# A change to a kernel

A Trainium2 kernel in Tile for eight cores. Each change is traced through the code before it is run; then its result is given, and at the end why.

## The inputs

From the reference program:

~~~python
kernel_name = 'mk_decoder_preln_d1_seqx_r4_e6a87b'
~~~

The reference program's inputs, by name, type and shape, before any split over the cores:

~~~text
x: bfloat16 [4, 512, 512]
ctx_2048: bfloat16 [4, 512, 512]
L0_attn_Wk: bfloat16 [512, 512]
L0_attn_Wv: bfloat16 [512, 512]
L0_attn_Wr: bfloat16 [512, 512]
L0_attn_Wo: bfloat16 [512, 512]
L0_attn_tm_k: bfloat16 [1, 1, 512]
L0_attn_tm_v: bfloat16 [1, 1, 512]
L0_attn_tm_r: bfloat16 [1, 1, 512]
L0_attn_time_decay: bfloat16 [512]
L0_attn_time_first: bfloat16 [512]
L0_attn_ln_g: bfloat16 [512]
L0_attn_ln_b: bfloat16 [512]
L0_xattn_w: bfloat16 [512]
L0_xattn_u: bfloat16 [512]
L0_ffn_gate_w: bfloat16 [1408, 512]
L0_ffn_up_w: bfloat16 [1408, 512]
L0_ffn_down_w: bfloat16 [512, 1408]
L0_ffn_gate_s: bfloat16 [1408]
L0_ffn_up_s: bfloat16 [1408]
L0_ffn_down_s: bfloat16 [512]
~~~

## The kernel

This version passes the check below. Lines that stand in the diff are not repeated here, as marked.

~~~python
import numpy as np
from concourse import mybir
import concourse.bass as bass
from concourse import masks
A = mybir.AluOpType
F = mybir.ActivationFunctionType
F32 = mybir.dt.float32
# ... lines 8 to 19 stand in the diff
    table = np.zeros((8, P, 4), np.float32)
    for r in range(8):
        odd = float(r % 2)
        table[r, :, 0] = odd
        table[r, :, 1] = 1.0 - odd
        table[r, :, 2] = (odd - 1.0) * BIG
# ... lines 26 to 36 stand in the diff
            return tpp.tile(list(shape), dt, name="tp", tag="tp")
        def st(shape, dt, name, tag=None):
            return sb.tile(list(shape), dt, name=name, tag=tag or shared.get(name, name))
        hsl = [slice(0, H), slice(H, T)]
        def exchange(dst, src):
            with tc.collective(replica_groups=GROUPS, shared_outs=[dst[:]], sems=1) as cc:
                n = cc.remote_dma_broadcast_einops(dst[:], src, remote_sem=cc.sems[0], repeat="R p f -> S p R f")
                cc.wait_inc(cc.sems[0], n, acquire=[dst[:]])
        xt = st([P, 2, 512], BF, "xt")
        xv = ins["x"][0].rearrange("(a p) d -> a p d", p=P)
        wn = {n: st([P, C, 512], BF, "n" + n) for n in ("Wk", "Wv", "Wr", "Wo")}
# ... lines 48 to 68 stand in the diff
            sp.dma_start(out=pr1[4 * i:4 * i + 4, :], in_=ins[n][0].rearrange("a (c p) -> (a c) p", p=P))
        wload("Wk")
# ... lines 71 to 84 stand in the diff
        nhalf = st([P, 1], F32, "nhalf")
        zero = st([P, 1], F32, "zero")
        masks.make_identity(nc, ident[:])
        gp.memset(ones[:], 1.0 / 512.0)
# ... lines 89 to 96 stand in the diff
        mv = st([P, 2, 2], F32, "mv")
        v0 = st([P, 2], F32, "v0")
        rs0 = st([P, 2], F32, "rs0")
        xn = st([P, 2, 512], BF, "xn")
        for a in range(2):
            ve.bn_stats(bst[:, a, :], xt[:, a, :])
            ve.bn_aggr(mv[:, a, :], bst[:, a, :])
            ve.tensor_scalar(v0[:, a:a + 1], mv[:, a, 1:2], EPS, None, A.add)
            gp.tensor_tensor(rs0[:, a:a + 1], v0[:, a:a + 1], nhalf[:], A.pow)
        for a in range(2):
            ve.tensor_scalar(xn[:, a, :], xt[:, a, :], mv[:, a, 0:1], rs0[:, a:a + 1], A.subtract, A.mult)
        ptx = bank([P, C, T], BF)
        def xtrans(a):
            for c in range(C):
                pe.transpose(ptx[:, c, a * P:(a + 1) * P], xn[:, a, c * P:(c + 1) * P], ident[:])
        wt = {n: st([P, C, 512], BF, "t" + n) for n in ("Wk", "Wv", "Wr", "Wo")}
        def wtrans(n, h):
            pt = tp([P, 2, 512], BF)
            for q in range(2):
# ... lines 116 to 122 stand in the diff
        diff = st([P, C, T], BF, "diff")
        tp1 = tp([P, 12], BF)
        pe.transpose(tp1[:], pr1[:], ident[0:12, 0:12])
        tm = st([P, 12], F32, "tm")
        sc.copy(tm[:], tp1[:])
        xtrans(0)
        sc.copy(xs[:, :, 1:H], ptx[:, :, 0:H - 1])
        xtrans(1)
# ... lines 131 to 176 stand in the diff
            ve.tensor_tensor_scan(PL[:, c, :], zero[:, 0:1].to_broadcast([P, T]), kb[:, c, :], -BIG, A.add, A.max)
        mE = st([P, C], F32, "mE")
        mR = st([P, 8, C], F32, "mR")
        nmE = st([P, C], F32, "nmE")
# ... lines 181 to 194 stand in the diff
        junk = st([P, T], BF, "junk")
        for c in range(C):
            sc.activation(f2l[:, c, :], kb[:, c, :], F.Exp, bias=nmE[:, c:c + 1], accum_out=cE[:, 1, c:c + 1])
# ... lines 198 to 205 stand in the diff
            ve.tensor_scalar(PP[:, c, :], PL[:, c, :], mc[:, c:c + 1], None, A.max)
        d2 = st([P, C, T], BF, "d2")
        ve.tensor_tensor(d2[:], kb[:], PP[:], A.subtract)
        ve.tensor_copy(PS1[:, :, 1:T], PP[:, :, 0:T - 1])
        ve.tensor_copy(PS1[:, :, 0], mc[:])
        f2 = st([P, C, T], BF, "f2")
        sc.activation(f2[:], d2[:], F.Exp)
        d1 = st([P, C, T], BF, "d1")
        ve.tensor_tensor(d1[:], PS1[:], PP[:], A.subtract)
        f1 = st([P, C, T], BF, "f1")
        sc.activation(f1[:], d1[:], F.Exp)
        s1 = st([P, C, T], BF, "s1")
# ... lines 218 to 304 stand in the diff
        lnd = st([P, C, T], F32, "lnd")
        rd = st([P, C, T], BF, "rd")
        pden, pnum = [None] * 2, [None] * 2
        def den1(h):
            ve.tensor_tensor(den[:, :, hsl[h]], ea[:, :, hsl[h]], BB[:, :, hsl[h]], A.mult)
            pden[h] = bank()
            for c in range(C):
                pe.matmul(pden[h][:, c, :], ident[:], eb[:, c, hsl[h]], start=True, stop=False)
                pe.matmul(pden[h][:, c, :], ident[:], den[:, c, hsl[h]], start=False, stop=True)
            sc.activation(lnd[:, :, hsl[h]], pden[h][:], F.Ln)
            sc.activation(rd[:, :, hsl[h]], lnd[:, :, hsl[h]], F.Exp, scale=-1.0)
        def num1(h):
            ve.tensor_tensor(num[:, :, hsl[h]], ea[:, :, hsl[h]], AA[:, :, hsl[h]], A.mult)
            pnum[h] = bank()
            for c in range(C):
                pe.matmul(pnum[h][:, c, :], ident[:], ev[:, c, hsl[h]], start=True, stop=False)
                pe.matmul(pnum[h][:, c, :], ident[:], num[:, c, hsl[h]], start=False, stop=True)
        def y1(h):
            ve.tensor_tensor(y[:, :, hsl[h]], pnum[h][:], rd[:, :, hsl[h]], A.mult)
        class Norm:
            def __init__(self, src, name):
                self.src = src
                self.xc = st([P, C, T], BF, "xc" + name)
                self.sq = st([P, C, T], BF, "sq" + name)
                self.lv = st([P, T], F32, "lv" + name)
                self.rs = st([P, 1, T], BF, "rs" + name)
                self.ps = [None, None]
            def mean(self, h):
                self.ps[h] = bank([P, 2, H])
                for c in range(C):
                    pe.matmul(self.ps[h][:, 0, :], ones[:], self.src[:, c, hsl[h]], start=c == 0, stop=c == C - 1)
# ... lines 336 to 411 stand in the diff
        e1 = st([P, C, T], BF, "e1")
        e1v = st([P, C, T], BF, "e1v")
        PS = st([P, C, T + 2], BF, "PS")
        QS = st([P, C, T + 2], BF, "QS")
        gp.memset(PS[:, :, 0:1], 0.0)
        gp.memset(QS[:, :, 0:1], 0.0)
        for c in range(C):
            ve.tensor_reduce(m2E[:, c:c + 1], k2[:, c, :], mybir.AxisListType.X, A.max)
# ... lines 420 to 446 stand in the diff
                                    par[:, 0:1], fac[:, 0, :], A.mult, A.mult)
        dgc = st([P, 2 * C, P], BF, "dgc")
        for i in range(2 * C):
            ve.tensor_scalar(dgc[:, i, :], ident[:], pqc[:, i // C, i % C:i % C + 1], None, A.mult)
        x2 = st([P, C, T], BF, "x2")
        y2 = st([P, C, T], BF, "y2")
        lnd2 = st([P, C, T], F32, "lnd2", "lnd")
        rd2 = st([P, C, T], BF, "rd2")
        for h in range(2):
            s = hsl[h]
            for c in range(C):
                pe.matmul(d2p[h][:, c, :], dgc[:, c, :], G[:, c, s], start=False, stop=c == C - 1)
            sc.activation(lnd2[:, :, s], d2p[h][:], F.Ln)
            sc.activation(rd2[:, :, s], lnd2[:, :, s], F.Exp, scale=-1.0)
        for h in range(2):
            s = hsl[h]
            for c in range(C):
# ... lines 464 to 503 stand in the diff
~~~

## The check

Each version is built for the chip and then run in the instruction-level simulator with its race detector on. The run must end, and the outputs must be finite and agree with the reference within bounds. A version can fail by a data race, a semaphore race, a deadlock, NaN or inf, wrong values, a read of memory that it has not written, or a refusal by the build. The simulator fills memory that was never written with NaN and refuses most reads of bytes that still belong to an earlier tile. Tile gives a tile its slot at its first write; tiles of one tag take their slots in the order in which the code first writes them, while other ready work may be reordered; a deadlock over slots is found when the kernel is built.

## Change 1, to the kernel above

~~~diff
--- before.py
+++ after.py
@@ -8,12 +8,16 @@
 BF = mybir.dt.bfloat16
 GROUPS = [list(range(8))]
 P, C, T, NJ, H = 128, 4, 256, 11, 128
+IS, IH, HS = 176, 88, 64
 EPS = 1e-5
 BIG = 1.0e38
 SHIFT = 20.0
 def input_shard_spec():
     tok = (("core_a", "core_b"), "hbm", None)
-    return {"x": tok, "ctx_2048": tok}
+    every = ("core_a", "core_b", "hbm")
+    return {"x": tok, "ctx_2048": tok, "L0_ffn_gate_w": (every, None), "L0_ffn_up_w": (every, None),
+            "L0_ffn_down_w": (every, None), "L0_ffn_gate_s": (every,), "L0_ffn_up_s": (every,),
+            "L0_ffn_down_s": (every,)}
 def kernel(tc, ins, outs):
     nc = tc.nc
     ve, sc, gp, pe, sp = nc.vector, nc.scalar, nc.gpsimd, nc.tensor, nc.sync
@@ -26,11 +30,10 @@
     table = nc.inline_tensor(table, name="parity_table")
     iota = nc.inline_tensor(np.tile(np.arange(T, dtype=np.float32), (P, 1)), name="step_table")
     with tc.sbuf_pool(name="sb", bufs=1) as sb, \
-            tc.psum_pool(name="bk", bufs=6) as bkp, tc.psum_pool(name="tp", bufs=2) as tpp, \
+            tc.psum_pool(name="bk", bufs=5) as bkp, tc.psum_pool(name="tp", bufs=3) as tpp, \
             tc.manual_schedule():
-        shared = {"or0": "gn", "or1": "un", "y2": "kb", "rd2": "rd", "e1": "d1", "e1v": "d2", "x2": "s1", "z3": "kbu",
-                  "k2": "PL", "xc3": "xc1", "sq3": "sq1",
-                  "hdn": "nWk", "sg": "nWv", "den": "rl", "num": "mn", "y": "f2l", "rw": "xmWk", "v2": "xmWv", "gr": "xn"}
+        shared = {"y2": "kb", "rd2": "rd", "e1": "d1", "e1v": "d2", "x2": "s1", "z3": "kbu",
+                  "k2": "PL", "xc3": "xc1", "sq3": "sq1"}
         def bank(shape=(P, C, H), dt=F32):
             return bkp.tile(list(shape), dt, name="bk", tag="bk")
         def tp(shape, dt):
@@ -48,21 +51,19 @@
         def wload(n):
             sp.dma_start(out=wn[n][:], in_=ins["L0_attn_" + n].rearrange("(m p) d -> p m d", p=P))
         pr1 = st([12, P], BF, "pr1")
-        pr2 = st([46, P], BF, "pr2")
-        row, col = 0, {}
-        names = ("L0_attn_time_first", "L0_attn_ln_g", "L0_attn_ln_b", "L0_xattn_w", "L0_xattn_u",
-                 "L0_ffn_gate_s", "L0_ffn_up_s", "L0_ffn_down_s")
-        pr2_dma = {}
-        for n in names:
-            k = ins[n].shape[0] // P
-            pr2_dma[n] = (row, k)
-            col[n.split("_", 1)[1]] = row
-            row += k
-        def pload(eng, n):
-            r0, k = pr2_dma[n]
-            eng.dma_start(out=pr2[r0:r0 + k, :], in_=ins[n].rearrange("(c p) -> c p", p=P))
+        names = ("L0_attn_time_first", "L0_attn_ln_g", "L0_attn_ln_b", "L0_xattn_w", "L0_xattn_u")
+        pr2 = st([4 * len(names), P], BF, "pr2")
+        pr3 = st([4, IH], BF, "pr3")
+        pr4 = st([1, HS], BF, "pr4")
+        col = {n.split("_", 1)[1]: 4 * i for i, n in enumerate(names)}
+        def pload(eng, i):
+            eng.dma_start(out=pr2[4 * i:4 * i + 4, :], in_=ins[names[i]].rearrange("(c p) -> c p", p=P))
         par = st([P, 4], F32, "par")
         steps = st([P, T], F32, "steps")
+        ct = st([P, 2, 512], BF, "ct")
+        gsn = st([IH, 2, 512], BF, "gsn")
+        usn = st([IH, 2, 512], BF, "usn")
+        dsn = st([HS, NJ * P], BF, "dsn")
         sp.dma_start(out=xt[:, 0, :], in_=xv[0])
         sc.dma_start(out=xt[:, 1, :], in_=xv[1])
         for i, n in enumerate(("L0_attn_tm_k", "L0_attn_tm_v", "L0_attn_tm_r")):
@@ -71,14 +72,11 @@
         wload("Wv")
         pid_a = sc.partition_id()
         sc.dma_start(out=par[:], in_=table[bass.ds(pid_a, 1), :, :].rearrange("a p f -> (a p) f"))
-        for n in names[4:]:
-            pload(sp, n)
+        sp.dma_start(out=pr3[0:2, :], in_=ins["L0_ffn_gate_s"].rearrange("(a p) -> a p", p=IH))
+        sp.dma_start(out=pr3[2:4, :], in_=ins["L0_ffn_up_s"].rearrange("(a p) -> a p", p=IH))
+        sp.dma_start(out=pr4[:], in_=ins["L0_ffn_down_s"].rearrange("(a p) -> a p", p=HS))
         wload("Wr")
         slot = (ve.partition_id() // 2) * 2
-        ct = st([P, 2, 512], BF, "ct")
-        gn = st([P, NJ, 512], BF, "gn")
-        un = st([P, NJ, 512], BF, "un")
-        dn = st([P, C, NJ * P], BF, "dn")
         ident = st([P, P], BF, "ident")
         ones = st([P, P], BF, "ones")
         eps = st([P, 1], F32, "eps")
@@ -89,8 +87,8 @@
         gp.memset(eps[:], EPS)
         gp.memset(nhalf[:], -0.5)
         gp.memset(zero[:], 0.0)
-        for n in names[:4]:
-            pload(gp, n)
+        for i in range(len(names)):
+            pload(gp, i)
         warm = st([P, 1], F32, "warm")
         sc.activation(warm[:], zero[:], F.Exp)
         bst = st([P, 2, 6], F32, "bst")
@@ -116,7 +114,9 @@
                 c = 2 * h + q
                 for m in range(C):
                     pe.transpose(pt[:, q, m * P:(m + 1) * P], wn[n][:, m, c * P:(c + 1) * P], ident[:])
-            sc.copy(wt[n][:, 2 * h:2 * h + 2, :], pt[:])
+            return pt
+        def wevac(n, h, pt, copy):
+            copy(wt[n][:, 2 * h:2 * h + 2, :], pt[:])
         xs = st([P, C, T], BF, "xs")
         hs = st([P, C], BF, "hs")
         hr = st([P, 8, C], BF, "hr")
@@ -131,46 +131,54 @@
         ve.tensor_copy(hs[:], ptx[:, :, T - 1])
         sc.copy(xs[:, :, H:T], ptx[:, :, H - 1:T - 1])
         exchange(hr, hs[:])
-        wtrans("Wk", 0)
-        wtrans("Wk", 1)
-        def mix(i, n, sl):
-            w = xm[n]
-            for c in range(C):
-                ve.tensor_scalar(w[:, c, sl], diff[:, c, sl], tm[:, 4 * i + c:4 * i + c + 1], None, A.mult)
-            ve.tensor_tensor(w[:, :, sl], w[:, :, sl], xs[:, :, sl], A.add)
+        for h in range(2):
+            wevac("Wk", h, wtrans("Wk", h), sc.copy)
+        xm = {n: st([P, C, T], BF, "xm" + n) for n in ("Wk", "Wv", "Wr")}
+        full = slice(0, T)
+        def mixa(i, n, sl):
+            for c in range(C):
+                ve.tensor_scalar(xm[n][:, c, sl], diff[:, c, sl], tm[:, 4 * i + c:4 * i + c + 1], None, A.mult)
+        def mixb(n, sl):
+            ve.tensor_tensor(xm[n][:, :, sl], xm[n][:, :, sl], xs[:, :, sl], A.add)
         def proj(n, h):
             ps = bank()
             for m in range(C):
                 for c in range(C):
                     pe.matmul(ps[:, m, :], wt[n][:, c, m * P:(m + 1) * P], xm[n][:, c, hsl[h]], start=c == 0, stop=c == C - 1)
             return ps
-        xm = {n: st([P, C, T], BF, "xm" + n) for n in ("Wk", "Wv", "Wr")}
-        full = slice(0, T)
         ve.tensor_tensor(diff[:, :, hsl[1]], ptx[:, :, hsl[1]], xs[:, :, hsl[1]], A.subtract)
-        mix(0, "Wk", hsl[1])
+        mixa(0, "Wk", hsl[1])
         ve.tensor_scalar(xs[:, :, 0], hr[:, bass.ds(slot, 1), :].rearrange("p a f -> p (a f)"), par[:, 0:1], None, A.mult)
+        mixb("Wk", hsl[1])
         ve.tensor_tensor(diff[:, :, hsl[0]], ptx[:, :, hsl[0]], xs[:, :, hsl[0]], A.subtract)
-        mix(0, "Wk", hsl[0])
+        mixa(0, "Wk", hsl[0])
+        gp.memset(wn["Wo"][0:1, 0, 0:2], 0.0)
+        gp.memset(gsn[0:1, 0, 0:2], 0.0)
         gp.memset(ct[0:1, 0, 0:2], 0.0)
-        gp.memset(wn["Wo"][0:1, 0, 0:2], 0.0)
+        wload("Wo")
+        sp.dma_start(out=gsn[:], in_=ins["L0_ffn_gate_w"].rearrange("(a p) d -> p a d", p=IH))
+        sp.dma_start(out=usn[:], in_=ins["L0_ffn_up_w"].rearrange("(a p) d -> p a d", p=IH))
+        sp.dma_start(out=dsn[:], in_=ins["L0_ffn_down_w"][:, :])
         sp.dma_start(out=ct[:], in_=ins["ctx_2048"][0].rearrange("(a p) d -> p a d", p=P))
-        wload("Wo")
         sp.dma_start(out=steps[:], in_=iota[:, :])
+        for h in range(2):
+            wevac("Wv", h, wtrans("Wv", h), sc.copy)
+        pq = st([P, 20], F32, "pq")
+        tp2 = tp([P, 20], BF)
+        pe.transpose(tp2[:], pr2[:], ident[0:20, 0:20])
         kb = st([P, C, T], BF, "kb")
         kps = [None, None]
-        for h in (1, 0):
-            kps[h] = proj("Wk", h)
-            sc.copy(kb[:, :, hsl[h]], kps[h][:])
-        tp2 = tp([P, 46], BF)
-        pe.transpose(tp2[:], pr2[:], ident[0:46, 0:46])
-        pq = st([P, 46], F32, "pq")
+        kps[1] = proj("Wk", 1)
         sc.copy(pq[:], tp2[:])
-        wtrans("Wv", 0)
-        wtrans("Wv", 1)
-        mix(1, "Wv", full)
-        def prm(n, c):
-            return pq[:, col[n] + c:col[n] + c + 1]
-        def prms(n, k):
+        sc.copy(kb[:, :, hsl[1]], kps[1][:])
+        mixb("Wk", hsl[0])
+        kps[0] = proj("Wk", 0)
+        sc.copy(kb[:, :, hsl[0]], kps[0][:])
+        mixa(1, "Wv", full)
+        mixb("Wv", full)
+        wr = [wtrans("Wr", 0), None]
+        wevac("Wr", 0, wr[0], ve.tensor_copy)
+        def prms(n, k=C):
             return pq[:, col[n]:col[n] + k]
         PL = st([P, C, T], BF, "PL")
         for c in range(C):
@@ -181,14 +189,26 @@
         ve.tensor_copy(mE[:], PL[:, :, T - 1])
         ve.tensor_scalar(nmE[:], PL[:, :, T - 1], -1.0, None, A.mult)
         kbu = st([P, C, T], BF, "kbu")
-        ub = pq[:, col["attn_time_first"]:col["attn_time_first"] + C].unsqueeze(2).to_broadcast([P, C, T])
-        gp.tensor_tensor(kbu[:], kb[:], ub, A.add)
+        gp.tensor_tensor(kbu[:], kb[:], prms("attn_time_first").unsqueeze(2).to_broadcast([P, C, T]), A.add)
         exchange(mR, mE[:])
         vb = st([P, C, T], BF, "vb")
-        for h in range(2):
-            vps = proj("Wv", h)
-            sc.copy(vb[:, :, hsl[h]], vps[:])
-        mix(2, "Wr", full)
+        vps = [proj("Wv", 0), None]
+        sc.copy(vb[:, :, hsl[0]], vps[0][:])
+        vps[1] = proj("Wv", 1)
+        wr[1] = wtrans("Wr", 1)
+        wsum = st([P, C], F32, "wsum")
+        wmean = st([P, C], F32, "wmean")
+        woc = st([P, C, 512], BF, "woc")
+        def wo_unit(h):
+            pt = wtrans("Wo", h)
+            for q in range(2):
+                c = 2 * h + q
+                sc.activation(wt["Wo"][:, c, :], pt[:, q, :], F.Copy, accum_out=wsum[:, c:c + 1])
+        sc.copy(vb[:, :, hsl[1]], vps[1][:])
+        wo_unit(0)
+        wevac("Wr", 1, wr[1], ve.tensor_copy)
+        mixa(2, "Wr", full)
+        mixb("Wr", full)
         f2l = st([P, C, T], BF, "f2l")
         cE = st([P, 2, C], F32, "cE")
         cR = st([P, 8, 2 * C], F32, "cR")
@@ -198,8 +218,37 @@
             ve.tensor_tensor_reduce(out=junk[:], in0=f2l[:, c, :], in1=vb[:, c, :], scale=1.0, scalar=0.0,
                                     op0=A.mult, op1=A.add, accum_out=cE[:, 0, c:c + 1])
         exchange(cR, cE[:].rearrange("p a c -> p (a c)"))
+        wo_unit(1)
+        rps = [proj("Wr", 0), proj("Wr", 1)]
         mc = st([P, C], F32, "mc")
         ve.tensor_scalar(mc[:], mR[:, bass.ds(slot, 1), :].rearrange("p a f -> p (a f)"), par[:, 0:1], par[:, 2:3], A.mult, A.add)
+        tp3 = tp([P, 5], BF)
+        pe.transpose(tp3[0:IH, 0:4], pr3[:], ident[0:4, 0:4])
+        pe.transpose(tp3[0:HS, 4:5], pr4[:], ident[0:1, 0:1])
+        fs = st([P, 5], F32, "fs")
+        ve.tensor_copy(fs[0:IH, 0:4], tp3[0:IH, 0:4])
+        ve.tensor_copy(fs[0:HS, 4:5], tp3[0:HS, 4:5])
+        dgf = st([IH, 4, IH], BF, "dgf")
+        gp.tensor_tensor(dgf[:], ident[0:IH, 0:IH].unsqueeze(1).to_broadcast([IH, 4, IH]),
+                         fs[0:IH, 0:4].unsqueeze(2).to_broadcast([IH, 4, IH]), A.mult)
+        dgd = st([HS, HS], BF, "dgd")
+        gp.tensor_tensor(dgd[:], ident[0:HS, 0:HS], fs[0:HS, 4:5].to_broadcast([HS, HS]), A.mult)
+        gl, ul, dl = st([P, C, IS], BF, "gl"), st([P, C, IS], BF, "ul"), st([P, NJ, HS], BF, "dl")
+        def share(src, dst, o):
+            for h in range(2):
+                pt = tp([P, 2, IS], F32)
+                for q in range(2):
+                    c = 2 * h + q
+                    for a in range(2):
+                        pe.matmul(pt[:, q, a * IH:(a + 1) * IH], src[:, a, c * P:(c + 1) * P], dgf[:, o + a, :], start=True, stop=True)
+                sc.copy(dst[:, 2 * h:2 * h + 2, :], pt[:])
+        def share_down():
+            dv = dsn[:].rearrange("h (r i) -> h r i", r=8)
+            for j0, j1 in ((0, 8), (8, NJ)):
+                pt = tp([P, j1 - j0, HS], F32)
+                for j in range(j0, j1):
+                    pe.matmul(pt[:, j - j0, :], dv[:, :, 16 * j:16 * j + 16], dgd[:], start=True, stop=True)
+                sc.copy(dl[:, j0:j1, :], pt[:])
         PP = st([P, C, T], BF, "PP")
         PS1 = st([P, C, T], BF, "PS1")
         for c in range(C):
@@ -218,87 +267,51 @@
         ve.tensor_tensor(s1[:], kbu[:], PS1[:], A.subtract)
         rl = st([P, C, T], BF, "rl")
         mn = st([P, C, T], BF, "mn")
+        ve.tensor_scalar(mn[:], s1[:], 0.0, None, A.min)
         ve.tensor_scalar(rl[:], s1[:], 0.0, None, A.max)
-        ve.tensor_scalar(mn[:], s1[:], 0.0, None, A.min)
         f2v = st([P, C, T], BF, "f2v")
         ve.tensor_tensor(f2v[:], f2[:], vb[:], A.mult)
+        th = st([P, C, T], BF, "th")
         eb = st([P, C, T], BF, "eb")
         ea = st([P, C, T], BF, "ea")
+        sc.activation(eb[:], mn[:], F.Exp)
         sc.activation(ea[:], rl[:], F.Exp, scale=-1.0)
-        sc.activation(eb[:], mn[:], F.Exp)
-        for src, w in ((gn, "gate"), (un, "up")):
-            gp.memset(src[0:1, 0, 0:2], 0.0)
-            sp.dma_start(out=src[:], in_=ins["L0_ffn_%s_w" % w].rearrange("(j p) d -> p j d", p=P))
-        gp.memset(dn[0:1, 0, 0:2], 0.0)
-        sp.dma_start(out=dn[:], in_=ins["L0_ffn_down_w"].rearrange("(c p) i -> p c i", p=P))
-        def diags(scale, k, name):
-            d = st([P, k, P], BF, name)
-            gp.tensor_tensor(d[:], ident[:].unsqueeze(1).to_broadcast([P, k, P]), scale.unsqueeze(2).to_broadcast([P, k, P]), A.mult)
-            return d
-        dgg = diags(prms("ffn_gate_s", NJ), NJ, "dgg")
+        for h in range(2):
+            sc.activation(th[:, :, hsl[h]], rps[h][:], F.Tanh, scale=0.5)
+        sc.preload_act_table_set("natural_log_exp_and_others")
+        share(gsn, gl, 0)
+        ev = st([P, C, T], BF, "ev")
+        xcen = st([P, 2, 512], BF, "xcen")
+        for a in range(2):
+            gp.tensor_scalar(xcen[:, a, :], xt[:, a, :], mv[:, a, 0:1], None, A.subtract)
+        gp.tensor_scalar(wmean[:], wsum[:], 1.0 / 512.0, None, A.mult)
+        for c in range(C):
+            gp.tensor_scalar(woc[:, c, :], wt["Wo"][:, c, :], wmean[:, c:c + 1], None, A.subtract)
+        for h in range(2):
+            gp.tensor_tensor(ev[:, :, hsl[h]], eb[:, :, hsl[h]], vb[:, :, hsl[h]], A.mult)
         ab0 = st([P, 2 * C], F32, "ab0")
         cs = cR[:, bass.ds(slot, 1), :].rearrange("p a f -> p (a f)")
         ve.tensor_scalar(ab0[:], cs, par[:, 0:1], None, A.mult)
-        ve.tensor_scalar(ab0[:, C:], ab0[:, C:], par[:, 1:2], None, A.add)
         AA = st([P, C, T + 2], BF, "AA")
         BB = st([P, C, T + 2], BF, "BB")
+        hgb = st([P, 2 * C], F32, "hgb")
+        ve.tensor_scalar(hgb[:], pq[:, col["attn_ln_g"]:col["attn_ln_g"] + 2 * C], 0.5, None, A.mult)
+        ve.tensor_scalar(ab0[:, C:], ab0[:, C:], par[:, 1:2], None, A.add)
+        uu = st([P, 2, C], F32, "uu")
+        ve.tensor_scalar(uu[:, 0, :], prms("xattn_u"), -60.0, 85.0, A.max, A.min)
         ve.tensor_copy(AA[:, :, 0], ab0[:, 0:C])
         ve.tensor_copy(BB[:, :, 0], ab0[:, C:])
+        ve.tensor_scalar(uu[:, 1, :], uu[:, 0, :], 0.0, 0.5, A.max, A.mult)
         def scan1(S, val, o, h):
             for c in range(C):
                 init = ab0[:, o + c:o + c + 1] if h == 0 else S[:, c, H:H + 1]
                 ve.tensor_tensor_scan(S[:, c, 1 + h * H:1 + h * H + H], f1[:, c, hsl[h]], val[:, c, hsl[h]], init, A.mult, A.add)
-        ev = st([P, C, T], BF, "ev")
-        gp.tensor_tensor(ev[:], eb[:], vb[:], A.mult)
-        wtrans("Wr", 0)
-        wtrans("Wr", 1)
-        th = st([P, C, T], BF, "th")
-        for h in range(2):
-            rps = proj("Wr", h)
-            sc.activation(th[:, :, hsl[h]], rps[:], F.Tanh, scale=0.5)
-        hgb = st([P, 2 * C], F32, "hgb")
-        ve.tensor_scalar(hgb[:], pq[:, col["attn_ln_g"]:col["attn_ln_g"] + 2 * C], 0.5, None, A.mult)
         gr = st([P, C, T], BF, "gr")
         br = st([P, C, T], BF, "br")
         for c in range(C):
+            gp.tensor_scalar(br[:, c, :], th[:, c, :], hgb[:, C + c:C + c + 1], hgb[:, C + c:C + c + 1], A.mult, A.add)
+        for c in range(C):
             gp.tensor_scalar(gr[:, c, :], th[:, c, :], hgb[:, c:c + 1], hgb[:, c:c + 1], A.mult, A.add)
-        for c in range(C):
-            gp.tensor_scalar(br[:, c, :], th[:, c, :], hgb[:, C + c:C + c + 1], hgb[:, C + c:C + c + 1], A.mult, A.add)
-        ew = st([P, C], F32, "ew")
-        sc.activation(ew[:], prms("xattn_w", C), F.Exp)
-        G = st([P, C, T], BF, "G")
-        for c in range(C):
-            sc.activation(G[:, c, :], steps[:], F.Exp, scale=prm("xattn_w", c))
-        uu = st([P, 2, C], F32, "uu")
-        ve.tensor_scalar(uu[:, 0, :], prms("xattn_u", C), -60.0, 85.0, A.max, A.min)
-        eu = st([P, C], F32, "eu")
-        sc.activation(eu[:], uu[:, 0, :], F.Exp)
-        ve.tensor_scalar(uu[:, 1, :], uu[:, 0, :], 0.0, 0.5, A.max, A.mult)
-        ve.tensor_scalar(uu[:, 1, :], uu[:, 1, :], -SHIFT, None, A.add)
-        sc.preload_act_table_set("natural_log_exp_and_others")
-        gT = st([P, NJ, C, P], BF, "gT")
-        uT = st([P, NJ, C, P], BF, "uT")
-        dT = st([P, NJ, 512], BF, "dT")
-        fill = []
-        def gu_unit(src, dst, diag, j):
-            def f():
-                pt = tp([P, C, P], F32)
-                for c in range(C):
-                    pe.matmul(pt[:, c, :], src[:, j, c * P:(c + 1) * P], diag[:, j, :], start=True, stop=True)
-                sc.copy(dst[:, j, :, :], pt[:])
-            return f
-        def d_unit(j):
-            def f():
-                pt = tp([P, 512], F32)
-                for c in range(C):
-                    pe.matmul(pt[:, c * P:(c + 1) * P], dn[:, c, j * P:(j + 1) * P], dgd[:, c, :], start=True, stop=True)
-                sc.copy(dT[:, j, :], pt[:])
-            return f
-        def filler(n):
-            for _ in range(min(n, len(fill))):
-                fill.pop(0)()
-        wtrans("Wo", 0)
-        wtrans("Wo", 1)
         y = st([P, C, T], BF, "y")
         den = st([P, C, T], BF, "den")
         num = st([P, C, T], BF, "num")
@@ -336,76 +349,94 @@
             def center(self, h):
                 s = hsl[h]
                 ve.tensor_tensor(self.xc[:, :, s], self.src[:, :, s], self.ps[h][:, 0:1, :].to_broadcast([P, C, H]), A.subtract)
+            def var(self, h):
+                s = hsl[h]
                 ve.tensor_tensor(self.sq[:, :, s], self.xc[:, :, s], self.xc[:, :, s], A.mult)
+                if self.ps[h] is None:
+                    self.ps[h] = bank([P, 2, H])
                 for c in range(C):
                     pe.matmul(self.ps[h][:, 1, :], ones[:], self.sq[:, c, s], start=c == 0, stop=c == C - 1)
-            def rstd(self, h):
-                s = hsl[h]
                 sc.activation(self.lv[:, s], self.ps[h][:, 1, :], F.Ln, bias=eps[:])
                 sc.activation(self.rs[:, 0, s], self.lv[:, s], F.Exp, scale=-0.5)
             def rsb(self, h):
                 return self.rs[:, :, hsl[h]].to_broadcast([P, C, H])
         n1 = Norm(y, "1")
+        n2 = Norm(None, "2")
         rw = st([P, C, T], BF, "rw")
         x1 = st([P, C, T], BF, "x1")
-        x1p = [None, None]
-        def x1start(h):
-            x1p[h] = bank()
+        x1p, x1c = [None, None], [None, None]
+        def x1start(h, lst, w, xr):
+            lst[h] = bank()
             for m in range(C):
-                pe.matmul(x1p[h][:, m, :], xt[:, h, m * P:(m + 1) * P], ident[:], start=m == 0, stop=False)
+                pe.matmul(lst[h][:, m, :], xr[:, h, m * P:(m + 1) * P], ident[:], start=m == 0, stop=False)
                 for c in range(C):
-                    pe.matmul(x1p[h][:, m, :], wt["Wo"][:, c, m * P:(m + 1) * P], br[:, c, hsl[h]], start=False, stop=False)
+                    pe.matmul(lst[h][:, m, :], w[:, c, m * P:(m + 1) * P], br[:, c, hsl[h]], start=False, stop=False)
+        def x1end(h, lst, w):
+            for m in range(C):
+                for c in range(C):
+                    pe.matmul(lst[h][:, m, :], w[:, c, m * P:(m + 1) * P], rw[:, c, hsl[h]], start=False, stop=m == C - 1 and c == C - 1)
+        def gain(h):
+            ve.tensor_tensor(rw[:, :, hsl[h]], n1.xc[:, :, hsl[h]], gr[:, :, hsl[h]], A.mult)
         def rw1(h):
             s = hsl[h]
             ve.tensor_tensor(rw[:, :, s], rw[:, :, s], n1.rsb(h), A.mult)
-            for m in range(C):
-                for c in range(C):
-                    pe.matmul(x1p[h][:, m, :], wt["Wo"][:, c, m * P:(m + 1) * P], rw[:, c, s], start=False, stop=m == C - 1 and c == C - 1)
-            sc.copy(x1[:, :, s], x1p[h][:])
-        deu = diags(eu[:], C, "deu")
-        dgu = diags(prms("ffn_up_s", NJ), NJ, "dgu")
-        dgd = diags(prms("ffn_down_s", C), C, "dgd")
-        fill += [gu_unit(gn, gT, dgg, j) for j in range(NJ)] + [gu_unit(un, uT, dgu, j) for j in range(NJ)]
-        fill += [d_unit(j) for j in range(NJ)]
+            x1end(h, x1c, woc)
+            sc.copy(n2.xc[:, :, s], x1c[h][:])
+        k2 = st([P, C, T], BF, "k2")
+        def kk(h):
+            ve.tensor_tensor(k2[:, :, hsl[h]], n2.xc[:, :, hsl[h]], n2.rsb(h), A.mult)
         v2 = st([P, C, T], BF, "v2")
+        gT, uT, dT = st([P, 8, C, IS], BF, "gT"), st([P, 8, C, IS], BF, "uT"), st([P, 8, NJ, HS], BF, "dT")
         scan1(BB, f2, C, 0)
         den1(0)
+        share(usn, ul, 2)
         scan1(AA, f2v, 0, 0)
         num1(0)
-        ptc = bank([P, C, T], BF)
-        for a in range(2):
-            for c in range(C):
-                pe.transpose(ptc[:, c, a * P:(a + 1) * P], ct[:, a, c * P:(c + 1) * P], ident[:])
         scan1(BB, f2, C, 1)
         y1(0)
         n1.mean(0)
         den1(1)
-        sc.copy(v2[:], ptc[:])
+        share_down()
+        with tc.collective(replica_groups=GROUPS, shared_outs=[gT[:], uT[:], dT[:]], sems=3) as cc:
+            incs = []
+            for i, (dst, src, pat) in enumerate(((gT, gl, "p c i -> p (c i)"), (uT, ul, "p c i -> p (c i)"), (dT, dl, "p c i -> p (c i)"))):
+                incs.append(cc.remote_dma_broadcast_einops(dst[:].rearrange("p r c i -> p r (c i)"), src[:].rearrange(pat),
+                                                           remote_sem=cc.sems[i], repeat="R p f -> S p R f"))
+            for i, dst in enumerate((gT, uT, dT)):
+                cc.wait_inc(cc.sems[i], incs[i], acquire=[dst[:]])
         scan1(AA, f2v, 0, 1)
         n1.center(0)
-        ve.tensor_tensor(rw[:, :, hsl[0]], n1.xc[:, :, hsl[0]], gr[:, :, hsl[0]], A.mult)
-        n1.rstd(0)
-        x1start(0)
+        n1.var(0)
+        gain(0)
+        x1start(0, x1c, woc, xcen)
         num1(1)
         y1(1)
         n1.mean(1)
         rw1(0)
-        n2 = Norm(x1, "2")
+        x1start(1, x1c, woc, xcen)
         n1.center(1)
-        ve.tensor_tensor(rw[:, :, hsl[1]], n1.xc[:, :, hsl[1]], gr[:, :, hsl[1]], A.mult)
-        n1.rstd(1)
-        x1start(1)
-        n2.mean(0)
+        n1.var(1)
+        gain(1)
+        n2.var(0)
         rw1(1)
-        n2.center(0)
-        n2.mean(1)
-        n2.rstd(0)
-        k2 = st([P, C, T], BF, "k2")
-        ve.tensor_tensor(k2[:, :, hsl[0]], n2.xc[:, :, hsl[0]], n2.rsb(0), A.mult)
-        n2.center(1)
-        n2.rstd(1)
-        filler(4)
-        ve.tensor_tensor(k2[:, :, hsl[1]], n2.xc[:, :, hsl[1]], n2.rsb(1), A.mult)
+        kk(0)
+        n2.var(1)
+        for h in range(2):
+            x1start(h, x1p, wt["Wo"], xt)
+            x1end(h, x1p, wt["Wo"])
+        ptc = tp([P, C, T], BF)
+        for a in range(2):
+            for c in range(C):
+                pe.transpose(ptc[:, c, a * P:(a + 1) * P], ct[:, a, c * P:(c + 1) * P], ident[:])
+        sc.copy(v2[:], ptc[:])
+        ew = st([P, C], F32, "ew")
+        eu = st([P, C], F32, "eu")
+        sc.activation(ew[:], prms("xattn_w"), F.Exp)
+        sc.activation(eu[:], uu[:, 0, :], F.Exp)
+        ve.tensor_scalar(uu[:, 1, :], uu[:, 1, :], -SHIFT, None, A.add)
+        kk(1)
+        deu = st([P, C, P], BF, "deu")
+        gp.tensor_tensor(deu[:], ident[:].unsqueeze(1).to_broadcast([P, C, P]), eu[:].unsqueeze(2).to_broadcast([P, C, P]), A.mult)
         m2E = st([P, C], F32, "m2E")
         m2R = st([P, 8, C], F32, "m2R")
         b1 = st([P, C], F32, "b1")
@@ -420,27 +451,30 @@
             ve.scalar_tensor_tensor(b1[:, c:c + 1], m2E[:, c:c + 1], -1.0, uu[:, 1, c:c + 1], A.mult, A.subtract)
             sc.activation(e1[:, c, :], k2[:, c, :], F.Exp, bias=b1[:, c:c + 1])
         exchange(m2R, m2E[:])
-        filler(3)
+        for h in range(2):
+            sc.copy(x1[:, :, hsl[h]], x1p[h][:])
+        G = st([P, C, T], BF, "G")
+        for c in range(C):
+            sc.activation(G[:, c, :], steps[:], F.Exp, scale=pq[:, col["xattn_w"] + c:col["xattn_w"] + c + 1])
         pq2E = st([P, 2, C], F32, "pq2E")
         pq2R = st([P, 8, 2 * C], F32, "pq2R")
+        d2p, n2p = [bank(), bank()], [bank(), bank()]
         for c in range(C):
             ve.tensor_tensor_scan(QS[:, c, 1:T + 1], ew[:, c:c + 1].to_broadcast([P, T]), e1[:, c, :], 0.0, A.mult, A.add)
             ve.tensor_tensor(e1v[:, c, :], e1[:, c, :], v2[:, c, :], A.mult)
+            if c == C - 1:
+                ve.tensor_copy(pq2E[:, 0, :], QS[:, :, T])
             ve.tensor_tensor_scan(PS[:, c, 1:T + 1], ew[:, c:c + 1].to_broadcast([P, T]), e1v[:, c, :], 0.0, A.mult, A.add)
+            for bks, S, E in ((d2p, QS, e1), (n2p, PS, e1v)):
+                for h in range(2):
+                    pe.matmul(bks[h][:, c, :], deu[:, c, :], E[:, c, hsl[h]], start=c == 0, stop=False)
+                    pe.matmul(bks[h][:, c, :], ident[:], S[:, c, hsl[h]], start=False, stop=False)
         dm = st([P, C], F32, "dm")
         fac = st([P, 1, C], F32, "fac")
-        ve.tensor_copy(pq2E[:, 0, :], QS[:, :, T])
         ve.tensor_copy(pq2E[:, 1, :], PS[:, :, T])
         exchange(pq2R, pq2E[:].rearrange("p a c -> p (a c)"))
         ve.tensor_tensor(dm[:], m2R[:, bass.ds(slot, 1), :].rearrange("p a f -> p (a f)"), m2E[:], A.subtract)
         sc.activation(fac[:, 0, :], dm[:], F.Exp)
-        filler(3)
-        d2p, n2p = [bank(), bank()], [bank(), bank()]
-        for h in range(2):
-            for bkt, S, E in ((d2p[h], QS, e1), (n2p[h], PS, e1v)):
-                for c in range(C):
-                    pe.matmul(bkt[:, c, :], deu[:, c, :], E[:, c, hsl[h]], start=c == 0, stop=False)
-                    pe.matmul(bkt[:, c, :], ident[:], S[:, c, hsl[h]], start=False, stop=False)
         pqc = st([P, 2, C], F32, "pqc")
         for i in range(2):
             ve.scalar_tensor_tensor(pqc[:, i, :], pq2R[:, bass.ds(slot, 1), i * C:(i + 1) * C].rearrange("p a f -> p (a f)"),
@@ -464,40 +498,56 @@
                 pe.matmul(n2p[h][:, c, :], dgc[:, C + c, :], G[:, c, s], start=False, stop=c == C - 1)
         n3 = Norm(x2, "3")
         z3 = st([P, C, T], BF, "z3")
-        for h in range(2):
+        def out2(h):
             s = hsl[h]
             ve.tensor_tensor(y2[:, :, s], n2p[h][:], rd2[:, :, s], A.mult)
             ve.tensor_tensor(x2[:, :, s], y2[:, :, s], x1[:, :, s], A.add)
             n3.mean(h)
-        for h in range(2):
-            n3.center(h)
-            n3.rstd(h)
-        for h in range(2):
-            s = hsl[h]
-            ve.tensor_tensor(z3[:, :, s], n3.xc[:, :, s], n3.rsb(h), A.mult)
-        filler(len(fill))
+        def zz(h):
+            ve.tensor_tensor(z3[:, :, hsl[h]], n3.xc[:, :, hsl[h]], n3.rsb(h), A.mult)
+        out2(0)
+        out2(1)
+        n3.center(0)
+        n3.var(0)
+        n3.center(1)
+        n3.var(1)
+        zz(0)
+        zz(1)
         hdn = st([P, NJ, T], BF, "hdn")
         sg = st([P, NJ, T], BF, "sg")
         groups = ((0, 4), (4, 8), (8, NJ))
-        for a in range(2):
+        def gateup(a, g):
             s = hsl[a]
-            for j0, j1 in groups:
-                k = j1 - j0
-                gb, ubk = bank(), bank()
-                for bkt, w in ((gb, gT), (ubk, uT)):
-                    for j in range(j0, j1):
-                        for c in range(C):
-                            pe.matmul(bkt[:, j - j0, :], w[:, j, c, :], z3[:, c, s], start=c == 0, stop=c == C - 1)
-                sc.activation(sg[:, j0:j1, s], gb[:, 0:k, :], F.Silu)
-                ve.tensor_tensor(hdn[:, j0:j1, s], ubk[:, 0:k, :], sg[:, j0:j1, s], A.mult)
-            op = bank([P, 512])
-            for c in range(C):
-                pe.matmul(op[:, c * P:(c + 1) * P], x2[:, c, s], ident[:], start=c == 0, stop=False)
+            j0, j1 = groups[g]
+            k = j1 - j0
+            bks = []
+            for w in (gT, uT):
+                bkt = bank()
+                for j in range(j0, j1):
+                    for c in range(C):
+                        pe.matmul(bkt[:, j - j0, :], w[:, :, c, 16 * j:16 * j + 16], z3[:, c, s], start=c == 0, stop=c == C - 1)
+                bks.append(bkt)
+            sc.activation(sg[:, j0:j1, s], bks[0][:, 0:k, :], F.Silu)
+            ve.tensor_tensor(hdn[:, j0:j1, s], bks[1][:, 0:k, :], sg[:, j0:j1, s], A.mult)
+        def down(a, b, cut):
+            s = hsl[a]
+            w = 512 // cut
+            op = tp([P, w], F32)
+            for c in range(b * C // cut, (b + 1) * C // cut):
+                pe.matmul(op[:, c * P - b * w:(c + 1) * P - b * w], x2[:, c, s], ident[:], start=c == b * C // cut, stop=False)
             for j in range(NJ):
-                pe.matmul(op[:], hdn[:, j, s], dT[:, j, :], start=False, stop=j == NJ - 1)
-            ob = st([P, 512], BF, "ob%d" % a)
+                pe.matmul(op[:], hdn[:, j, s], dT[:, b * 8 // cut:(b + 1) * 8 // cut, j, :], start=False, stop=j == NJ - 1)
+            ob = st([P, w], BF, "ob%d%d" % (a, b))
             ve.tensor_copy(ob[:], op[:])
-            orc = st([P, 8, 512], BF, "or%d" % a)
+            orc = st([P, 8, w], BF, "or%d%d" % (a, b))
             exchange(orc, ob[:])
-            dst = outs[0][:, :, :].flatten().rearrange("(r a p d) -> a p r d", r=8, a=2, p=P)
-            sp.dma_start(out=dst[a], in_=orc[:])
+            dst = outs[0][:, :, :].flatten().rearrange("(r a p b d) -> a b p r d", r=8, a=2, p=P, b=cut)
+            sp.dma_start(out=dst[a, b], in_=orc[:])
+        for g in range(3):
+            gateup(0, g)
+        gateup(1, 0)
+        down(0, 0, 1)
+        gateup(1, 1)
+        gateup(1, 2)
+        down(1, 0, 2)
+        down(1, 1, 2)
~~~

### Trace

1. Hunks in order.
   - Header: new `IS, IH, HS = 176, 88, 64`; FFN weights and scales are now split eight ways.
   - Pools: `bk` goes from 6 to 5 bufs, `tp` from 2 to 3; `shared` loses twelve aliases (`or0`, `or1`, `hdn`, `sg`, `den`, `num`, `y`, `rw`, `v2`, `gr` among them).
   - Loads: `pr2` shrinks to 20 rows; `pr3`, `pr4`, `gsn`, `usn`, `dsn` are new; `gn`, `un`, `dn` go.
   - Projections: `wtrans` now returns `pt`, evacuated by `wevac`; `mix` splits into `mixa`/`mixb`; Wo gets `wsum`, `woc`.
   - Scaling: `dgf`, `dgd`, `share`, `share_down`, then one collective with three semaphores fills `gT`, `uT`, `dT`.
   - Norm 2 runs on centred weights (`xcen`, `woc`); PSUM order changes.
   - Cross attention interleaves `d2p`/`n2p` matmuls with the scans.
   - FFN: `gateup`, `down` with a two-way cut, `or00`, `or10`, `or11`.

2. FFN index order. Core r holds hidden units r*176 to r*176+175. `gateup` uses `w[:, :, c, 16 * j:16 * j + 16]`: 8 x 16 = 128 rows (r, k), with global unit r*176+16j+k. `share_down` takes `dv[:, :, 16 * j:16 * j + 16]` of `"h (r i)"`, i=176, the same units in the same order. j=0 uses 0..15, j=5 uses 80..95, j=10 uses 160..175. Down outputs: `dT[:, 4:8, j, :]` for b=1 is 4 x 64 = 256 columns; c=2,3 land at 0 and 128 in `op`. The contraction agrees.

3. Scales. `pr3` is [4, 88]; its transpose fills `tp3[0:88, 0:4]`. `pr4` gives one column at 4:5. Does that single bf16 transpose hurt a neighbour? A 2-byte transpose writes a 4-byte word, and an unpaired last slot zeroes the next half-word: column 4 starts at byte 8, so column 5 is zeroed, which nobody reads. `fs` is read exactly where written. `dgf[:, o + a, :]` with o=0 or 2 selects columns 0..3.

4. PSUM tile sizes. `pt` in `share` is 2*176*4 = 1408 B; in `share_down` 8*64*4 = 2048 B, then 768 B; `ptc` is 4*256*2 = 2048 B; `op` is 2048 or 1024 B. Each fits one bank, and 5+3 = 8 banks.

5. Slots of `bk`: can five deadlock? The first writes come in the order ptx, kps1, kps0, vps0, vps1, rps0, rps1, pden0, pnum0, n1.ps0, pden1, x1c0, pnum1, n1.ps1, x1c1, n2.ps0, n2.ps1, x1p0, x1p1, both d2p, both n2p. x1c1 can take pden1's slot, whose last reader is the Ln in `den1(1)`, issued earlier. n2p1 needs x1p0, released by `sc.copy(x1[:, :, hsl[h]], x1p[h][:])`, written before that loop. n3.ps0 takes x1p1's slot after the same copy. No cycle appears.

6. Slots of `tp`: Wr0, Wr1 and Wo0 can be live together; Wo1 needs Wr0's slot, freed by `wevac("Wr", 0, wr[0], ve.tensor_copy)`, far earlier on the vector queue. `share` tiles leave by `sc.copy` in order.

7. Accumulation groups. In the interleaved loop `start=c == 0` clears the bank once; c=1..3 find clear bits in their own columns and overwrite, then the `ident` matmul adds. The Trainium skill's PSUM page states that a matmul without the first flag overwrites where the bit is clear. `n2.var` writes and reads only row 1 of its bank.

8. Norm 2 values. `wsum` sums `wt["Wo"]` over 512 outputs; `woc` subtracts sum/512; `xcen` subtracts the token mean. So `x1c` is x1 minus its mean, which is what the removed mean and centre produced. `x1p` gives the uncentred x1 later. `k2` shares `PL`, whose last readers (the `PP` loop) come before `kk(0)`.

9. Moved reads. `mixb("Wk", hsl[0])` follows both the `xs[:, :, 0]` write and `mixa`. `QS[:, :, T]` is copied only at c=3 after its scan. `v2` is written before `e1v`. `full`, `xm`, `wr` and `fs` are assigned before use. Nothing is left using `prm`, `diags`, `fill` or `rstd`.

10. SBUF space. All tiles are in one `bufs=1` pool, one slot per tag. Does the unaliased set fit? Every `st` tile is printed. Running bytes per partition (32 B rounding):
   - `xt`, `nW*`, `pr1` to `pr4`, `par`, `steps`, `ct`, `gsn`, `usn`, `dsn`: 29,280.
   - `ident`, `ones`, small, `xn`, `tW*`: 48,512.
   - `xs`, `hs`, `hr`, `diff`, `tm`, three `xm`, `pq`, `kb`, `PL`, `mE`/`mR`/`nmE`, `kbu`, `vb`: 67,392.
   - `wsum`, `wmean`, `woc`, `f2l`, `cE`, `cR`, `junk`, `mc`, `fs`, `dgf`, `dgd`, `gl`, `ul`, `dl`: 79,520.
   - `PP`, `PS1`, `d2`, `f2`, `d1`, `f1`, `s1`, `rl`, `mn`, `f2v`, `th`, `eb`, `ea`: 106,144.
   - `ev`, `xcen`, `ab0`, `AA`, `BB`, `hgb`, `uu`, `gr`, `br`, `y`, `den`, `num`, `lnd`, `rd`: 130,880.
   - two norms at 5,632, `rw`, `x1`, `v2`: 148,288.
   - `gT`, `uT`, `dT` at 11,264 each: 182,080.
   - `ew`, `eu`, `deu`, `m2E`, `m2R`, `b1`, `PS`, `QS`, `G`, small, `dgc`, `lv3`, `rs3`: 193,536.
   - `hdn`, `sg` at 5,632: 204,800; three `ob` 2,048 and `or00`, `or10`, `or11` 16,384: 223,232.

11. Against the limit. The Trainium skill's SBUF page gives 224 KiB active, about 208 KiB (212,992 B) after the 16 KiB descriptor scratch; `pload(gp, i)` uses that software path. 223,232 exceeds it by 10,240 B. Cross-check on the earlier version: dropped are `gn`, `un`, `dn` (33,792), `dgg`, `dgu`, old `dgd` (6,656); added are 39,936 from unaliasing and about 18,500 of new tiles. The net is near +17,900, so the earlier total is about 205,300, inside 208 KiB. The count is consistent with a passing parent. Only if the builder reserved under 6,144 B of the 229,376 would the new set fit.

12. Weighing. Dataflow, slots and accumulation close on their lines. The remaining finding is the space sum: removing the aliases from `shared` and adding staging tiles takes one pool to 218 KiB where about 208 KiB is usable. The build would meet that before any instruction runs. The doubt is whether the whole 16 KiB is withheld in this build. The forecast is a refusal for lack of SBUF.

Verdict before the run: the build refuses it (chance of passing: 42 in 100).

### Result

The version was refused by the build.

~~~text
AssertionError: matmul: the stationary operand (lhsT) lowers to [[1408, 64], [176, 8], [1, 16]], which must be a [K, M] pattern with exactly one free dimension (got 3 dims including the partition dim); slice or rearrange lhsT so its free dims merge (the compiler back end: "RHS AP can only have one free dimension")
~~~

## Trying a fix

The message refuses a matmul's lhsT. Its pattern `[[1408, 64], [176, 8], [1, 16]]` is `dv[:, :, 16 * j:16 * j + 16]` in `share_down`: 64 partitions of `dsn` (row 11 * 128 = 1408), eight ranks 176 apart, 16 units each. 176 is not 16, so the two free dims cannot merge. The change set this off by grouping 16 units of every rank. `gateup` repeats the slip: its stationary slice of `gT` or `uT` steps 704 over r and 1 over i. Both sides need one order with a single step. Natural order, unit 128j+k, makes the down slice contiguous. Storing the gate and up shares with c innermost puts unit r*176+i of chunk c at 4*(r*176+i)+c, so 128 units step by 4 even across ranks, and each share stays one contiguous run for the broadcast.

~~~diff
--- before.py
+++ after.py
@@ -234,5 +234,5 @@
         dgd = st([HS, HS], BF, "dgd")
         gp.tensor_tensor(dgd[:], ident[0:HS, 0:HS], fs[0:HS, 4:5].to_broadcast([HS, HS]), A.mult)
-        gl, ul, dl = st([P, C, IS], BF, "gl"), st([P, C, IS], BF, "ul"), st([P, NJ, HS], BF, "dl")
+        gl, ul, dl = st([P, IS, C], BF, "gl"), st([P, IS, C], BF, "ul"), st([P, NJ, HS], BF, "dl")
         def share(src, dst, o):
             for h in range(2):
@@ -242,11 +242,10 @@
                     for a in range(2):
                         pe.matmul(pt[:, q, a * IH:(a + 1) * IH], src[:, a, c * P:(c + 1) * P], dgf[:, o + a, :], start=True, stop=True)
-                sc.copy(dst[:, 2 * h:2 * h + 2, :], pt[:])
+                sc.copy(dst[:, :, 2 * h:2 * h + 2].rearrange("p i c -> p c i"), pt[:])
         def share_down():
-            dv = dsn[:].rearrange("h (r i) -> h r i", r=8)
             for j0, j1 in ((0, 8), (8, NJ)):
                 pt = tp([P, j1 - j0, HS], F32)
                 for j in range(j0, j1):
-                    pe.matmul(pt[:, j - j0, :], dv[:, :, 16 * j:16 * j + 16], dgd[:], start=True, stop=True)
+                    pe.matmul(pt[:, j - j0, :], dsn[:, j * P:(j + 1) * P], dgd[:], start=True, stop=True)
                 sc.copy(dl[:, j0:j1, :], pt[:])
         PP = st([P, C, T], BF, "PP")
@@ -387,5 +386,5 @@
             ve.tensor_tensor(k2[:, :, hsl[h]], n2.xc[:, :, hsl[h]], n2.rsb(h), A.mult)
         v2 = st([P, C, T], BF, "v2")
-        gT, uT, dT = st([P, 8, C, IS], BF, "gT"), st([P, 8, C, IS], BF, "uT"), st([P, 8, NJ, HS], BF, "dT")
+        gT, uT, dT = st([P, 8, IS, C], BF, "gT"), st([P, 8, IS, C], BF, "uT"), st([P, 8, NJ, HS], BF, "dT")
         scan1(BB, f2, C, 0)
         den1(0)
@@ -524,7 +523,8 @@
             for w in (gT, uT):
                 bkt = bank()
+                wf = w[:].rearrange("p r i c -> p (r i) c")
                 for j in range(j0, j1):
                     for c in range(C):
-                        pe.matmul(bkt[:, j - j0, :], w[:, :, c, 16 * j:16 * j + 16], z3[:, c, s], start=c == 0, stop=c == C - 1)
+                        pe.matmul(bkt[:, j - j0, :], wf[:, j * P:(j + 1) * P, c], z3[:, c, s], start=c == 0, stop=c == C - 1)
                 bks.append(bkt)
             sc.activation(sg[:, j0:j1, s], bks[0][:, 0:k, :], F.Silu)
~~~

Every stationary slice now has one free dim: step 1 in `dsn`, step 4 in `gT` and `uT`. Gate, up and down agree on unit 128j+k, and all tile sizes are unchanged. The refusal may have hidden others: the printed tiles still total 223,232 B against about 212,992 B usable, and `down` pairs a moving operand of two free dims with the flat `op`. Those weigh more than the new layout does. Chance of passing: 60 in 100.

The patched version was refused by the build.

~~~text
ValueError: Not enough space for pool "sb" with 218 kb per partition, max_allocated=0 in MemoryType.SB. There was 207.8740234375 kb per partition left
Pool allocated at kernel.py:32
~~~

### A second try, on top of the first

The first fault is gone: no stationary operand is refused, and the space shortage that step 11 of the trace foresaw now shows. The message asks 218 kb per partition for pool `sb` where 207.87 are left. The printed tiles sum to 223,232 B, exactly 218 KiB; 207.874 KiB is about 212,863 B, so about 10,370 B must go. Each tag of this `bufs=1` pool keeps its own slot, and the change dropped twelve aliases from `shared`. A repair can share slots whose first tenant is finished. `hdn` on `nWk` and `sg` on `nWv` save 4,096 B each, `rw` on `xmWk` and `v2` on `xmWv` 2,048 B each: 12,288 B. Their tenants end in `wtrans` or `proj`, long before the new writes, and no exchange buffer is among them.

~~~diff
--- before.py
+++ after.py
@@ -34,5 +34,6 @@
             tc.manual_schedule():
         shared = {"y2": "kb", "rd2": "rd", "e1": "d1", "e1v": "d2", "x2": "s1", "z3": "kbu",
-                  "k2": "PL", "xc3": "xc1", "sq3": "sq1"}
+                  "k2": "PL", "xc3": "xc1", "sq3": "sq1",
+                  "hdn": "nWk", "sg": "nWv", "rw": "xmWk", "v2": "xmWv"}
         def bank(shape=(P, C, H), dt=F32):
             return bkp.tile(list(shape), dt, name="bk", tag="bk")
~~~

The pool falls to 210,944 B, about 1,900 B under the limit. Every last reader of the four old tiles is a tensor-engine instruction issued well before the new first write, so the added waits close no cycle. What remains is what the space error may have hidden: a slot deadlock in PSUM, a race around the three-semaphore collective, or wrong values from the c-innermost layout. The counts favour a pass. Chance of passing: 72 in 100.

The patched version passed the check.

The run confirms both repairs together for the check; the patched version was not run on a chip. The patch cures the fault. It gives up the grouping of 16 units per rank, and four slots are shared again, so `hdn`, `sg`, `rw` and `v2` wait for their old tenants. The second try says "dropped twelve aliases"; the diff of change 1 drops ten. The two-dim moving operand in `down` was accepted.

## Why change 1 failed

The first rule comes from the message: a stationary operand may have one free dimension. The earlier kernel's `dn[:, c, j * P:(j + 1) * P]` and `src[:, j, c * P:(c + 1) * P]` kept it, each a contiguous run. The second rule: a pool with one slot per tag and no `offset=` needs the sum of its tags, each at its largest tile, to fit; the aliases in `shared` had protected that.

On a chip. The build refuses this version, so no program exists and nothing reaches a chip.

The trace in hindsight. The forecast of a refusal was right, but the build first stopped elsewhere. Step 12 decided it with "The remaining finding is the space sum"; a matmul operand was refused before that. Step 2 quoted both slices, checked only index order and did not ask whether they were legal.

The space finding held all the same: with the operands mended, the build refused the pool at the total of step 10. The limit was about 212,863 B, slightly under the 212,992 B of step 11.

False besides: step 1, "loses twelve aliases": ten. Step 11, "39,936 from unaliasing": 16,384 + 8,192 + 12,288 = 36,864, because `nWk` and `nWv` shrink back to 4,096 B; hence the net is +14,848, not "near +17,900", and the earlier total 208,384, not "about 205,300".

No step rested on left-out lines.

To carry over. When a change re-slices a matmul's stationary operand, write out its step and count pairs and check that the free dims merge into one, besides checking that the indices select the right elements. One refusal can hide the next, so keep the space sum in view after the first is mended.
